# A change to a kernel

A Trainium2 kernel in raw Bass. Each change is traced through the code before it is run; then its result is given, and at the end why.

## The inputs

From the reference program:

~~~python
kernel_name = 'mk_sandwich_d1_jaxref_r8_baf5f8'
~~~

The reference program's inputs, by name, type and shape:

~~~text
L0_attn_x: float32 [4, 1024, 128]
L0_attn_w_qkv: float32 [384, 128]
L0_attn_w_out: float32 [128, 128]
L0_attn_sorf_signs: float32 [16, 4, 3, 64]
L0_attn_sorf_scales: float32 [16, 4, 64]
L0_ffn_gate_w: float32 [8, 128]
L0_ffn_gate_b: float32 [8]
L0_ffn_w1: float32 [8, 128, 512]
L0_ffn_b1: float32 [8, 512]
L0_ffn_w2: float32 [8, 512, 128]
L0_ffn_b2: float32 [8, 128]
~~~

## The kernel

This version passes the check below. Parts that the changes do not touch are left out, as marked.

~~~python
from contextlib import ExitStack
import numpy as np
import concourse.bass as bass
from concourse import mybir
F32 = mybir.dt.float32
F16 = mybir.dt.float16
I32 = mybir.dt.int32
U32 = mybir.dt.uint32
ALU = mybir.AluOpType
ACT = mybir.ActivationFunctionType
AX = mybir.AxisListType
P = 128
NC, L, E = 4, 1024, 128
NT = L // P
CH = 4
NH, D, M = 16, 8, 32
HG = P // M
NG = NH // HG
W = HG * (D + 1)
SP_ = 64
HALF = D // 2
GH = HG * HALF
SLOTS = 4
NX, HID = 8, 512
HC = HID // P
N = NC * L
TT = N // P
NB = (2 * N + NX * (P - 1)) // P
LN_EPS = 1e-5
DEN_EPS = 1e-6
CHUNKS = TT // CH
UN = 8
HB = 4
HOT = 4
ROUNDS = -(-(NB + 2) // UN)
def bc(ap, axis, n):
    shape = list(ap.shape)
    shape.insert(axis, n)
    return ap.unsqueeze(axis).to_broadcast(shape)
def sandwich_kernel(nc, x, wqk, wv, wo, sgn1, sgn2, sgn3, scl, gate_w, gate_b, w1, b1, w2, b2,
# ... lines 41 to 43 left out
    xn_d = nc.dram_tensor("xn_rows", (N, E), F32, kind="Internal").ap()
    y_d = nc.dram_tensor("y_rows", (2 * N + UN * P, E), F32, kind="Internal").ap()
    xn_v = xn_d.rearrange("(t p) e -> p t e", p=P)
    y_v = y_d[0:2 * N, :].rearrange("(t p) e -> p t e", p=P)
    with ExitStack() as ctx:
        def sb(name, shape, dt=F32):
            return ctx.enter_context(nc.sbuf_tensor(name, shape, dt))
        def sem(name):
            return ctx.enter_context(nc.semaphore(name))
        bank = [ctx.enter_context(nc.psum_tensor(f"bank{i}", [P, 512], F32)) for i in range(8)]
        T_BANK, V_BANK, Z_BANK, S_BANK = bank[0], bank[1], bank[2], bank[3]
        QK_BANK, PHI_BANK = bank[4:6], bank[6:8]
        RT_BANK = V_BANK, QK_BANK[0], V_BANK, QK_BANK[1]
        LAST_BANK = PHI_BANK[0]
# ... lines 58 to 104 left out
        x2T = sb("x2T", [P, 2, 512])
        w1_sb, w2_sb = sb("w1_sb", [P, NX, HID]), sb("w2_sb", [P, NX, HC, E])
        w1c = sb("w1c", [P, 2, HID])
        b1_sb, b1_all = sb("b1_sb", [64, P]), sb("b1_all", [P, P], F16)
        b1_h = sb("b1_h", [64, P], F16)
# ... lines 110 to 138 left out
        eb3, ebf, ebp = sb("eb3", [1, NB, NX]), sb("ebf", [1, NB]), sb("ebp", [1, UN * (ROUNDS + 1)])
        words_f, words_i = sb("words_f", [1, 2, ROUNDS + 1]), sb("words_i", [1, ROUNDS + 1], I32)
        next_i = sb("next_i", [1, ROUNDS], I32)
        ix = sb("ix", [P, 6, NB])
        idx = sb("idx", [P, 2, NB], U32)
        gat_i, sca_i = sb("gat_i", [P, UN], U32), sb("sca_i", [P, UN], U32)
        taken = [0]
        def carve(a, b, dt=F32):
            words = a * b * (1 if dt == F32 else 2) // (1 if dt == F32 else 4)
            flat = qphi[:, :, :].rearrange("p g l -> p (g l)")[:, taken[0]:taken[0] + words]
            taken[0] += words
            return (flat if dt == F32 else flat.bitcast(dt)).rearrange("p (a b) -> p a b", a=a)
        xg, xgT = carve(UN, E), carve(2, E)
        hid, y_sb = carve(2, HID), carve(UN, E)
        XG_BANK, H_BANK, Y_BANK = bank[0:2], bank[4:6], bank[6:8]
        IDX_BANK, RANK_BANK, TOTAL_BANK = bank[2], bank[4], bank[5]
# ... lines 155 to 157 left out
        s = {k: sem(k) for k in (
            "route_const", "sm_sub", "sm_exp", "masks", "ranked", "hot_ready", "hot_part", "hot_tile", "hot_used", "sel_ready", "bias_ready", "idx_done",
            "idx_ready", "eb_ready", "gi_ready", "si_ready", "xg_done", "xg_copied", "w1_ready", "h_done", "hid_ready",
            "y_done", "y_ready", "u_done", "f_var", "f_rstd", "f_norm",
            "o_ready", *(f"{k}_land{i}" for k in "gs" for i in range(UN)),
            "y_ld0", "y_ld1", "carried", "f_bias", "o_st",
# ... lines 164 to 172 left out
        S = type("Sems", (), s)
        block = ctx.enter_context(nc.Block())
        def drive(step):
            step(-1, False, False, True)
            step(0, False, True, True)
            return step
        @block.sync
        def _(sp):
# ... lines 181 to 197 left out
            for half in range(2):
                sp.dma_start(b2_sb[32 * half:32 * half + NX, :], b2).then_inc(S.ld_b, 16)
            sp.dma_start(w1_sb[:, :, :], w1.rearrange("x p f -> p x f")).then_inc(S.ld_w, 16)
            sp.dma_start(w2_sb[:, :, :, :], w2.rearrange("x (c p) o -> p x c o", p=P)).then_inc(S.ld_w, 16)
            def store(c, h):
                sp.wait_ge(S.xn2_ready, 2 * c + h + 1)
                sp.dma_start(xn_v[:, bass.ds(NT * c + CH * h, CH), :], xn2[:, h, :, :])\
                    .then_inc(S.xn_st1 if h else S.xn_st0, 16)
            def step(c, prev, cur, nxt):
                if prev:
                    store(c - 1, 0)
                    store(c - 1, 1)
# ... lines 210 to 216 left out
            def load(k, q):
                for half, dst in enumerate((y1, y2)):
                    sp.dma_start(dst[:, bass.ds(CH * k, CH), :], y_v[:, bass.ds(TT * half + CH * k, CH), :])\
                        .then_inc(S.y_ld1 if q else S.y_ld0, 16)
            load(0, 0)
# ... lines 222 to 226 left out
            with sp.Fori(0, CHUNKS) as k:
                sp.wait_ge(S.o_ready, k + 1)
                sp.dma_start(out_d[:, bass.ds(CH * k, CH), :], y2[:, bass.ds(CH * k, CH), :]).then_inc(S.o_st, 16)
            sp.wait_ge(S.o_st, 16 * CHUNKS)
        @block.gpsimd
        def _(pool):
            own = [0]
            def settle(ins):
                ins.then_inc(S.pool_own, 1)
                own[0] += 1
                pool.wait_ge(S.pool_own, own[0])
# ... lines 238 to 260 left out
            def selectors():
                pool.memset(sel2[:, :, :], 0.0)
                settle(pool.memset(sel1[:, :, :, :], 0.0))
                for half in range(2):
                    settle(pool.affine_select(out=sel1[:, :, :, :], in_=sel1[:, :, :, :], compare_op=ALU.not_equal,
                                              fill=1.0, base=-32 * half, channel_multiplier=1,
                                              pattern=[[-HC, NX], [-1, HC], [0, P]]))
                    ins = pool.affine_select(out=sel2[:, :, :], in_=sel2[:, :, :], compare_op=ALU.not_equal,
                                             fill=1.0, base=-32 * half, channel_multiplier=1,
                                             pattern=[[-1, NX], [0, P]])
                    settle(ins)
                pool.tensor_copy(carrier[0:1, 1:2], mhalf[0:1, 0:1]).then_inc(S.sel_ready, 1)
            def power(src, dst, h, have, value, done):
                pool.wait_ge(have, value)
                pool.tensor_tensor(dst[:, h, :], src[:, h, :], mhalf[:, :], ALU.pow).then_inc(done, 1)
            def add_rotated(c, p):
                pool.wait_ge(S.rope_read, 4 * c + p + 1)
                if p >= 2 or not (isinstance(c, int) and c == 0):
                    pool.wait_ge(S.rl_ready, 4 * c + p - 1)
                for h in range(2):
# ... lines 281 to 288 left out
            def rot_low(c, p):
                pool.wait_ge(S.rh_ready, 4 * c + p + 1)
                parts = rot4[:, 2 * p:2 * p + 2, :, :, :, :].rearrange("p t a g s x -> p (t a g) s x")
                pool.tensor_tensor(parts[:, :, 1, :], rot[:, p % 2, :].rearrange("p (b x) -> p b x", x=2 * GH),
                                   parts[:, :, 0, :], ALU.subtract).then_inc(S.rl_ready, 1)
            def add_x(c, h):
                pool.wait_ge(S.z_read, 2 * c + h + 1)
                pool.tensor_tensor(x2_sb[:, bass.ds(NT * c + CH * h, CH), :],
                                   x_sb[:, bass.ds(NT * c + CH * h, CH), :], z_sb[:, h, :, :],
                                   ALU.add).then_inc(S.x2_ready, 1)
            def scale_v(c, h):
                pool.wait_ge(S.e_ready, 2 * c + h + 1)
                pool.wait_ge(S.v_copied, 2 * c + h + 1)
                ts = slice(CH * h, CH * h + CH)
                pool.tensor_tensor(
                    vext[:, ts, :].rearrange("p t (h d) -> p (t h) d", d=D + 1)[:, :, 0:D],
                    v_sb[:, ts, :].rearrange("p t (h d) -> p (t h) d", d=D),
                    bc(ek[:, ts, :].rearrange("p t h -> p (t h)"), 2, D),
                    ALU.mult).then_inc(S.vext_ready, 1)
            def step(c, prev, cur, nxt):
                if prev:
                    power(zvp, zr, 0, S.z_var, 2 * c - 1, S.z_rstd)
                if nxt:
                    for h in range(2):
                        power(vpe, rstd, h, S.ln1_var, 2 * c + 3 + h, S.ln1_rstd)
                if isinstance(c, int) and c == 0:
                    route_constants()
                if prev:
# ... lines 317 to 352 left out
            def hot_tiles(m, q):
                pool.wait_ge(S.hot_ready, m + 1)
                at = slice(HOT * m, HOT * m + HOT) if isinstance(m, int) else bass.ds(HOT * m, HOT)
                pool.tensor_tensor(hot_b[:, q, :, 1, :], hot_a[:, q, :, :], bc(jtab[:, at], 2, NB), ALU.mult)\
                    .then_inc(S.hot_tile, 1)
            selectors()
# ... lines 359 to 361 left out
            def block_step(n, i):
                if i % 2:
                    return
                fixed = isinstance(n, int)
                gathers = [j for j in range(2) if not fixed or n + j < NB]
                scatters = [j for j in range(2) if not fixed or LAG <= n + j < NB + LAG]
                if gathers:
                    pool.wait_ge(S.gi_ready, n + gathers[-1] + 1)
                if scatters:
                    pool.wait_ge(S.y_ready, n + scatters[-1] - LAG + 1)
                if not (fixed and n == 0):
                    pool.wait_ge(S.carried, n)
                pool.tensor_tensor(carrier[0:1, 1:2], mhalf[0:1, 0:1], mhalf[0:1, 0:1], ALU.add)\
                    .then_inc(S.carried, 2)
                for j in gathers:
                    pool.indirect_dma_start(
                        out=xg[:, i + j, :], out_offset=None, in_=xn_d,
                        in_offset=bass.IndirectOffsetOnAxis(ap=gat_i[:, i + j:i + j + 1], axis=0))\
                        .then_inc(s[f"g_land{i + j}"], 16)
                for j in scatters:
                    k = (i + j - LAG) % UN
                    pool.indirect_dma_start(
                        out=y_d, out_offset=bass.IndirectOffsetOnAxis(ap=sca_i[:, k:k + 1], axis=0),
                        in_=y_sb[:, k, :], in_offset=None).then_inc(s[f"s_land{k}"], 16)
            rounds(pool, block_step, NB + LAG, 2 * UN)
            def power_f(k, q):
                pool.wait_ge(S.f_var, k + 1)
                pool.tensor_tensor(zr[:, q, :], zvp[:, q, :], mhalf[:, :], ALU.pow).then_inc(S.f_rstd, 1)
                pool.wait_ge(S.f_rstd, k + 1)
                pool.tensor_tensor(zb[:, q, :], zm[:, q, :], zr[:, q, :], ALU.mult).then_inc(S.f_bias, 1)
            def add_x2(k):
                pool.wait_ge(S.f_norm, k + 1)
                ts = bass.ds(CH * k, CH)
                pool.tensor_tensor(y2[:, ts, :], x2_sb[:, ts, :], y1[:, ts, :], ALU.add).then_inc(S.o_ready, 1)
            power_f(0, 0)
# ... lines 397 to 404 left out
        def _(act):
            def copy(src, dst, have, value, done):
                act.wait_ge(have, value)
                act.activation(dst, src, ACT.Copy).then_inc(done, 1)
            def features_k(c, t):
                act.wait_ge(S.pk_done, NT * c + t + 1)
                act.activation(kphi[:, t, :], PHI_BANK[t % 2][:, :], ACT.Exp).then_inc(S.ek_done, 1)
            def features_q(c, j):
                act.wait_ge(S.pq_done, 2 * NG * c + j + 1)
                h, g = j // NG, j % NG
                act.activation(qphi[:, g, 512 * h:512 * h + 512], PHI_BANK[j % 2][:, :],
                               ACT.Exp).then_inc(S.eq_done, 1)
            def square(c, p):
                act.wait_ge(S.rot_ready, 4 * c + p + 1)
                if p >= 2:
                    act.wait_ge(S.nrm_ready, 4 * c + p - 1)
                else:
                    if not (isinstance(c, int) and c == 0):
                        act.wait_ge(S.nrm_ready, 4 * c + p - 1)
                act.activation(sq[:, p % 2, :], rot[:, p % 2, :], ACT.Square).then_inc(S.sq_done, 1)
            def rot_high(c, p):
                act.wait_ge(S.rot_ready, 4 * c + p + 1)
                act.activation(rot4[:, 2 * p:2 * p + 2, :, :, 0:SLOTS:2, :].rearrange("p t a g s x -> p (t a g) s x"),
                               bc(rot[:, p % 2, :].rearrange("p (b x) -> p b x", x=2 * GH), 2, 2), ACT.Copy)\
                    .then_inc(S.rh_ready, 1)
            def factors(c, h):
                act.wait_ge(S.nrm_ready, 4 * c + 2 * h + 2)
                ts = slice(CH * h, CH * h + CH)
                act.activation(eq_all[:, bass.ds(NT * c + CH * h, CH), :], nrm[:, ts, 0, :], ACT.Exp, scale=-0.5)
                act.activation(vext[:, ts, :].rearrange("p t (h d) -> p t h d", d=D + 1)[:, :, :, D],
                               nrm[:, ts, 1, :], ACT.Exp, scale=-0.5)
                act.activation(ek[:, ts, :], nrm[:, ts, 1, :], ACT.Exp, scale=-0.5).then_inc(S.e_ready, 1)
            def copy_rot(c, p, q):
                act.wait_ge(S.rt_done, 8 * c + 4 * q + p + 1)
                act.activation((qT if q else kT)[:, :, 2 * P * p:2 * P * p + 2 * P],
                               RT_BANK[p][:, :].bitcast(F16).rearrange("p (g t) -> p g t", g=NG), ACT.Copy)\
                    .then_inc(S.rt_copied, 1)
            def copy_v(c, h):
                copy(V_BANK[:, :], v_sb[:, CH * h:CH * h + CH, :].rearrange("p t f -> p (t f)"),
                     S.v_done, 2 * c + h + 1, S.v_copied)
# ... lines 445 to 513 left out
            def hot_parts(m, q):
                act.wait_ge(S.hot_ready, m + 1)
                act.activation(hot_b[:, q, :, 0, :], hot_a[:, q, :, :], ACT.Copy, scale=part1[:, 0:1])\
                    .then_inc(S.hot_part, 1)
            act.wait_ge(S.route_const, 1)
            hot_groups(act, hot_parts)
            def block_step(n, i):
                if not (isinstance(n, int) and (n < 1 or n > NB)):
                    act.wait_ge(S.h_done, n)
                    act.activation(hid[:, (i - 1) % 2, :], H_BANK[(i - 1) % 2][:, :], ACT.Relu)\
                        .then_inc(S.hid_ready, 1)
                if isinstance(n, int) and n == 5:
                    act.wait_ge(S.sm_sub, 1)
                    act.activation(expo, prob, ACT.Exp).then_inc(S.sm_exp, 1)
            rounds(act, block_step, NB + 2, UN)
            def weigh(k, q):
                act.wait_ge(S.y_ld1 if q else S.y_ld0, 16 * (k - q) + 32)
                for t in range(CH):
                    at = bass.ds(CH * k + t, 1)
                    ins = act.activation(tile(y1, at), tile(y1, at), ACT.Copy, scale=gates[:, 0, at])
                ins.then_inc(S.u_done, 1)
            def normalise(k, q):
                act.wait_ge(S.f_bias, k + 1)
                for t in range(CH):
                    at = bass.ds(CH * k + t, 1)
                    ins = act.activation(tile(y1, at), tile(y2, at), ACT.Identity, scale=zr[:, q, t:t + 1],
                                         bias=zb[:, q, t:t + 1])
                ins.then_inc(S.f_norm, 1)
# ... lines 542 to 550 left out
        def _(pe):
            pe.wait_ge(S.pool_const, 1)
            def transposes(dst, tiles, done):
                for i, src in enumerate(tiles):
                    ins = pe.transpose(dst[:, P * i:P * i + P], src, ident[:, :])
                ins.then_inc(done, 1)
            def x_transposes(c, h):
                pe.wait_ge(S.xn_ready, 2 * c + h + 1)
                transposes(T_BANK if h else V_BANK, [xn[:, CH * h + t, :] for t in range(CH)], S.xt_done)
            def project(c, p):
                pe.wait_ge(S.xt_copied, 2 * c + p // 2 + 1)
                if p >= 2 or not (isinstance(c, int) and c == 0):
                    pe.wait_ge(S.rope_read, 4 * c + p - 1)
                for t in (2 * p, 2 * p + 1):
                    ins = pe.matmul(QK_BANK[p % 2][:, 2 * E * (t % 2):2 * E * (t % 2 + 1)],
                                    xT[:, P * t:P * t + P], wqk_sb[:, :], start=True, stop=True)
                ins.then_inc(S.qk_done, 1)
            def project_v(c, h):
                if h:
                    pe.wait_ge(S.v_copied, 2 * c + 1)
                for t in range(CH):
                    ins = pe.matmul(V_BANK[:, E * t:E * t + E], xT[:, P * (CH * h + t):P * (CH * h + t) + P],
                                    wv_sb[:, :], start=True, stop=True)
                ins.then_inc(S.v_done, 1)
            def rot_transposes(c, p, q):
                dst = RT_BANK[p][:, :].bitcast(F16)
                for g in range(NG):
                    for t in range(2):
                        at = 2 * P * g + P * t
                        ins = pe.transpose(dst[:, at:at + P],
                                           rot4[:, 2 * p + t, 1 - q, g, :, :].rearrange("p s x -> p (s x)"),
                                           ident16[:, :])
                ins.then_inc(S.rt_done, 1)
            def phi_k(c, t):
                for g in range(NG):
                    ins = pe.matmul(PHI_BANK[t % 2][:, P * g:P * g + P], kT[:, g, P * t:P * t + P], sorf[:, g, :],
                                    start=True, stop=True, skip_group_check=True)
                ins.then_inc(S.pk_done, 1)
            def sums(c, t):
                pe.wait_ge(S.ek_done, NT * c + t + 1)
                if t % CH == 0:
                    pe.wait_ge(S.vext_ready, 2 * c + t // CH + 1)
                if t == 0 and not (isinstance(c, int) and c == 0):
                    pe.wait_ge(S.s_ready, c)
                    if not (isinstance(c, int) and c == 1):
                        pe.wait_ge(S.lg_read, 2 * c - 2)
                for g in range(NG):
# ... lines 598 to 602 left out
            def phi_q(c, j):
                if j < 2:
                    pe.wait_ge(S.ek_done, NT * c + NT - 1 + j)
                else:
                    pe.wait_ge(S.eq_done, 2 * NG * c + j - 1)
                h, g = j // NG, j % NG
                pe.matmul(PHI_BANK[j % 2][:, :], sorf[:, g, :], qT[:, g, 512 * h:512 * h + 512],
                          start=True, stop=True).then_inc(S.pq_done, 1)
# ... lines 611 to 624 left out
            def att_transposes(c, h):
                pe.wait_ge(S.nu_read, 4 * c + 2 * h + 2)
                transposes(T_BANK, [att[:, CH * h + t, :] for t in range(CH)], S.at_done)
            def out_project(c, h, dst=Z_BANK):
                pe.wait_ge(S.at_copied, 2 * c + h + 1)
                for t in range(CH):
                    ins = pe.matmul(dst[:, E * t:E * t + E], attT[:, h, P * t:P * t + P], wo_sb[:, :],
                                    start=True, stop=True)
                ins.then_inc(S.z_done, 1)
            def second_transform():
                pe.wait_ge(S.u_ready, 1)
                pe.matmul(PHI_BANK[0][0:SP_, 0:P], had_sb[:, :], u2[:, :], start=True, stop=True)\
                    .then_inc(S.t2_done, 1)
            def third_transform():
                pe.wait_ge(S.u_ready, 2)
                for g in range(NG):
                    ins = pe.matmul(PHI_BANK[1][:, M * g:M * g + M],
                                    u3[:, g, :, :, :].rearrange("p s h x -> p (s h x)"),
                                    had_sb[:, 0:M], start=True, stop=True, skip_group_check=True)
                ins.then_inc(S.t3_done, 1)
            def x2_transposes(c, h):
                pe.wait_ge(S.xn2_ready, 2 * c + h + 1)
                transposes(T_BANK, [xn2[:, h, t, :] for t in range(CH)], S.x2t_done)
            def logits(c, h):
                pe.wait_ge(S.x2t_copied, 2 * c + h + 1)
                for t in range(CH):
                    ins = pe.matmul((S_BANK if h else Z_BANK)[:, NX * t:NX * t + NX], x2T[:, h, P * t:P * t + P], gw_sb[:, :],
                                    start=True, stop=True)
                ins.then_inc(S.lg_done, 1)
            def step(c, prev, cur, nxt):
                for t in range(NT):
# ... lines 656 to 678 left out
                    if nxt and t == 5:
# ... lines 680 to 682 left out
                        x_transposes(c + 1, 1)
                        if not cur:
                            second_transform()
                            pe.wait_ge(S.ld_proj, 32)
# ... lines 687 to 692 left out
                        if j == 0:
                            pe.wait_ge(S.rt_copied, 8 * c + 8)
                        phi_q(c, j)
                        if j < 2:
                            sums(c, NT - 2 + j)
                    if nxt and j == 0:
                        project_v(c + 1, 0)
                    if prev and j == 0:
                        if nxt:
                            pe.wait_ge(S.xt_copied, 2 * c + 4)
                        x2_transposes(c - 1, 0)
                    if nxt and j == 2:
                        project(c + 1, 2)
                    if prev and j == 3:
                        pe.wait_ge(S.z_read, 2 * c if cur else 2 * c - 1)
                        logits(c - 1, 0)
                    if nxt and j == 4:
                        project(c + 1, 3)
                        project_v(c + 1, 1)
                if cur:
                    outputs(c, 0)
                    outputs(c, 1)
                if prev:
                    pe.wait_ge(S.x2t_copied, 2 * c - 1)
                    x2_transposes(c - 1, 1)
                if nxt:
                    pe.wait_ge(S.rl_ready, 4 * c + 5)
                    pe.wait_ge(S.v_copied, 2 * c + 4)
                    rot_transposes(c + 1, 0, 0)
                if cur:
                    outputs(c, 2)
                if nxt:
                    pe.wait_ge(S.rope_read, 4 * c + 7)
                    pe.wait_ge(S.rl_ready, 4 * c + 6)
                    rot_transposes(c + 1, 1, 0)
                    if not cur:
                        third_transform()
                if cur:
                    outputs(c, 3)
                    if prev:
                        pe.wait_ge(S.x2t_copied, 2 * c)
                    att_transposes(c, 0)
                if nxt:
                    pe.wait_ge(S.rt_copied, 8 * c + 9)
                    pe.wait_ge(S.rl_ready, 4 * c + 7)
                    rot_transposes(c + 1, 2, 0)
                if prev:
                    logits(c - 1, 1)
                if cur:
                    if prev:
                        pe.wait_ge(S.lg_read, 2 * c - 1)
                    else:
                        pe.wait_ge(S.ld_gate, 64)
                    out_project(c, 0)
                if nxt:
                    pe.wait_ge(S.rope_read, 4 * c + 8)
                    pe.wait_ge(S.rl_ready, 4 * c + 8)
                    rot_transposes(c + 1, 3, 0)
            step(-1, False, False, True)
            pe.wait_ge(S.sorf_ready, 1)
            step(0, False, True, True)
            with pe.Fori(1, NC - 1) as c:
                step(c, True, True, True)
            step(NC - 1, True, True, False)
            step(NC, True, False, False)
            pe.wait_ge(S.masks, 1)
            pe.wait_ge(S.route_const, 1)
            pe.matmul(RANK_BANK[:, 0:TT * NX], tri16[:, :], mask16[:, :], start=True, stop=True)
            pe.matmul(TOTAL_BANK[:, 0:TT * NX], ones16[:, :], mask16[:, :], start=True, stop=True).then_inc(S.ranked, 1)
            def place(m, q):
                pe.wait_ge(S.hot_part, m + 1)
                pe.wait_ge(S.hot_tile, m + 1)
                for i in range(HOT):
                    ins = pe.matmul(IDX_BANK[:, 0:2 * NB], hot_r[:, q, i, :],
                                    hot_b[:, q, i, :, :].rearrange("p c b -> p (c b)"),
                                    start=(isinstance(m, int) and m + i == 0), stop=False, skip_group_check=True)
                ins.then_inc(S.hot_used, 1)
            hot_groups(pe, place)
            def gather_transposes(b, i):
                q = i % 2
                pe.wait_ge(s[f"g_land{i}"], landed(b, i))
                pe.transpose(XG_BANK[q][:, 0:E], xg[:, i, :], ident[:, :]).then_inc(S.xg_done, 1)
            def hidden(b, q, e):
                pe.wait_ge(S.xg_copied, b + 1)
                pe.wait_ge(S.w1_ready, b + 1)
                pe.matmul(H_BANK[q][:, :], b1_all[:, :],
                          sel1[:, bass.ds(e, 1), :, :].rearrange("p o c t -> p (o c t)"),
                          start=True, stop=False, skip_group_check=True)
                for c in range(HC):
                    dst = H_BANK[q][:, P * c:P * c + P]
                    ins = pe.matmul(dst, w1c[:, q, P * c:P * c + P],
                                    xgT[:, q, :], start=False, stop=True, skip_group_check=True)
                ins.then_inc(S.h_done, 1)
            def output(b, q, e, between):
                pe.wait_ge(S.hid_ready, b + 1)
                dst = Y_BANK[q]
                for c in range(HC):
                    pe.matmul(dst[:, 0:E], hid[:, q, P * c:P * c + P],
                              w2_sb[:, bass.ds(e, 1), c, :].rearrange("p o f -> p (o f)"),
                              start=(c == 0), stop=False, skip_group_check=True)
                    if c == 0:
                        between()
                pe.matmul(dst[:, 0:E], sel2[:, bass.ds(e, 1), :].rearrange("p o t -> p (o t)"), b2_all[:, :],
                          start=False, stop=True, skip_group_check=True).then_inc(S.y_done, 1)
            pe.wait_ge(S.eb_ready, 1)
            pe.wait_ge(S.sel_ready, 1)
            pe.wait_ge(S.bias_ready, 1)
            pe.wait_ge(S.ld_w, 32)
            expert_of, word = {}, []
            def unpack(k):
                if k <= UN:
                    expert_of[k - 2] = pe.snap((word[0] >> (3 * k)) & (NX - 1))
            def block_step(n, i):
                if not (isinstance(n, int) and n >= NB):
                    gather_transposes(n, i)
                if not (isinstance(n, int) and (n < 1 or n > NB)):
                    hidden(n - 1, (i - 1) % 2, expert_of[i - 1])
                if not (isinstance(n, int) and n < 2):
                    output(n - 2, i % 2, expert_of[i - 2], lambda: unpack(i + 2))
                else:
                    unpack(i + 2)
            def expert_round(n, count):
                at = slice(n // UN, n // UN + 1) if isinstance(n, int) else bass.ds(n // UN, 1)
                _, word[:] = nc.values_load_multi_w_load_instructions(
                    words_i[0:1, at], engines=(pe.engine,), min_val=0, max_val=NX ** (UN + 1) - 1)
                for k in range(2):
                    unpack(k)
            rounds(pe, block_step, NB + 2, UN, expert_round)
        @block.vector
        def _(dve):
            done = [0]
            base = [0]
            def mark(ins):
                ins.then_inc(S.dve_done, 1)
                done[0] += 1
            def settle():
                dve.wait_ge(S.dve_done, base[0] + done[0])
            def statistics(tiles, st, m, v, h, ready, minus_mean=None):
                for t, src in enumerate(tiles):
                    ins = dve.bn_stats(st[:, h, t, :], src)
                mark(ins)
                settle()
                if minus_mean is None:
                    dve.tensor_copy(carrier[:, 0:1], mhalf[:, 0:1])
                for t in range(CH):
                    ins = dve.bn_aggr(m[:, h, t, :], st[:, h, t, :])
                mark(ins)
                settle()
                if minus_mean is not None:
                    dve.tensor_scalar(minus_mean[:, h, :], m[:, h, :, 0], -1.0, None, ALU.mult)
                dve.tensor_scalar(v[:, h, :], m[:, h, :, 1], LN_EPS, None, ALU.add).then_inc(ready, 1)
            def normalise(dst, src, m, r, h, finished):
                for t in range(CH):
                    ins = dve.tensor_scalar(dst[t], src[t], m[:, h, t, 0:1], r[:, h, t:t + 1],
                                            ALU.subtract, ALU.mult)
                ins.then_inc(finished, 1)
            def x_tiles(c, h):
                return [x_sb[:, bass.ds(NT * c + CH * h + t, 1), :].rearrange("p o e -> p (o e)")
                        for t in range(CH)]
            def rope(c, p):
                dve.wait_ge(S.qk_done, 4 * c + p + 1)
                if p >= 2:
                    dve.wait_ge(S.rot_ready, 4 * c + p - 1)
                elif not (isinstance(c, int) and c == 0):
                    dve.wait_ge(S.rot_ready, 4 * c + p - 1)
                qk = QK_BANK[p % 2]
                dve.tensor_tensor(rc[:, p % 2, :].rearrange("p (t r i) -> p t r i", t=2, i=HALF),
                                  qk[:, :].rearrange("p (t r i) -> p t r i", t=2, i=HALF),
                                  bc(cos_sb[:, 2 * p:2 * p + 2, :], 2, 2 * E // HALF), ALU.mult)
                for h in range(2):
                    dst, src = (b.rearrange("p (t a h f) -> p t a h f", t=2, a=2, h=2)[:, :, :, k]
                                for b, k in ((rs_[:, p % 2, :], h), (qk[:, :], 1 - h)))
                    ins = dve.tensor_tensor(dst, src, bc(sin_sb[:, 2 * p:2 * p + 2, h, :], 2, 2), ALU.mult)
                ins.then_inc(S.rope_read, 1)
            def squares(c, p):
                dve.wait_ge(S.sq_done, 4 * c + p + 1)
                dve.tensor_reduce(
                    nrm[:, 2 * p:2 * p + 2, :, :].rearrange("p t a (g h) -> p (t a g) h", g=NG),
                    sq[:, p % 2, :].rearrange("p (b s h i) -> p b h s i", s=2, h=HG, i=HALF),
                    AX.XY, ALU.add).then_inc(S.nrm_ready, 1)
            def mask_sums(c):
                dve.wait_ge(S.s_done, c + 1)
                dve.tensor_tensor(s_sb[:, :].rearrange("p (g w) -> p g w", g=NG)[:, :, 0:W],
                                  S_BANK[:, 0:NG * W].rearrange("p (g w) -> p g w", g=NG),
                                  bc(sm_sb[:, :], 1, NG), ALU.mult).then_inc(S.s_ready, 1)
            def divide(c, n):
                dve.wait_ge(S.nu_done, 4 * c + n + 1)
                nu = PHI_BANK[n % 2][:, 0:2 * NG * W].rearrange("p (t h d) -> p t h d", t=2, d=D + 1)
                eqs = eq_all[:, bass.ds(NT * c + 2 * n, 2), :]
                d0, d1, d2, d3 = (den[:, n % 2, k, :, :] for k in range(4))
                mark(dve.scalar_tensor_tensor(out=d0, in0=nu[:, :, :, D], scalar=1.0 / M, in1=eqs,
                                              op0=ALU.mult, op1=ALU.mult))
                settle()
                mark(dve.tensor_scalar(d1, d0, DEN_EPS, None, ALU.max))
                settle()
                mark(dve.reciprocal(d2, d1))
                settle()
                mark(dve.scalar_tensor_tensor(out=d3, in0=d2, scalar=1.0 / M, in1=eqs,
                                              op0=ALU.mult, op1=ALU.mult))
                settle()
                dve.tensor_tensor(
                    att[:, 2 * n:2 * n + 2, :].rearrange("p t (h d) -> p (t h) d", d=D),
                    nu.rearrange("p t h d -> p (t h) d")[:, :, 0:D],
                    bc(d3.rearrange("p t h -> p (t h)"), 2, D), ALU.mult).then_inc(S.nu_read, 1)
            def z_statistics(c, h, src=Z_BANK):
                dve.wait_ge(S.z_done, 2 * c + h + 1)
                statistics([src[:, E * t:E * t + E] for t in range(CH)], zst, zmv, zvp, h, S.z_var)
            def z_normalise(c, h, src=Z_BANK):
                dve.wait_ge(S.z_rstd, 2 * c + h + 1)
                normalise([z_sb[:, h, t, :] for t in range(CH)], [src[:, E * t:E * t + E] for t in range(CH)],
                          zmv, zr, h, S.z_read)
            def x2_tiles(c, h):
                return [x2_sb[:, bass.ds(NT * c + CH * h + t, 1), :].rearrange("p o e -> p (o e)")
                        for t in range(CH)]
            def y_statistics(c, h):
                dve.wait_ge(S.x2_ready, 2 * c + h + 1)
                statistics(x2_tiles(c, h), yst, ymv, yvp, h, S.y_var)
            def y_normalise(c, h):
                dve.wait_ge(S.y_rstd, 2 * c + h + 1)
                if not (isinstance(c, int) and c == 0):
                    dve.wait_ge(S.xn_st1 if h else S.xn_st0, 16 * c)
                normalise([xn2[:, h, t, :] for t in range(CH)], x2_tiles(c, h), ymv, yr, h, S.xn2_ready)
            def read_logits(c, h):
                dve.wait_ge(S.lg_done, 2 * c + h + 1)
                dve.tensor_tensor(logit[:, bass.ds(NT * c + CH * h, CH), :],
                                  (S_BANK if h else Z_BANK)[:, 0:NX * CH].rearrange("p (t e) -> p t e", e=NX),
                                  bc(gb_sb[:, :], 1, CH), ALU.add).then_inc(S.lg_read, 1)
# ... lines 920 to 979 left out
            def by_head(ap):
                return ap.rearrange("k (s h i) -> k s h i", s=2, i=HALF)
# ... lines 982 to 1017 left out
            squares(0, 3)
            dve.wait_ge(S.ld_gate, 64)
            dve.wait_ge(S.x_rest, 16)
            step(0, False, True, True)
            base[0], done[0] = done[0], 0
            start = base[0]
            with dve.Fori(1, NC - 1) as c:
                base[0] = start + (c - 1) * MARKS
                step(c, True, True, True)
                assert done[0] == MARKS, done[0]
            base[0], done[0] = start + (NC - 2) * MARKS, 0
            step(NC - 1, True, True, False)
            halves = (0, Z_BANK), (1, LAST_BANK)
            for h, src in halves:
                z_statistics(NC - 1, h, src)
            for h, src in halves:
                z_normalise(NC - 1, h, src)
            for h, _ in halves:
                y_statistics(NC - 1, h)
            for h, _ in halves:
                y_normalise(NC - 1, h)
            dve.wait_ge(S.ld_b, 64)
            dve.wait_ge(S.route_const, 1)
            for src, high, dst in ((b1_sb, b1_h, b1_all), (b2_sb, b2_h, b2_all)):
                mark(dve.tensor_copy(high[:, :], src[:, :]))
                settle()
                dve.tensor_copy(dst[0:32, :], src[0:32, :])
                ins = dve.tensor_tensor(dst[32:64, :], src[32:64, :], high[32:64, :], ALU.subtract)
            ins.then_inc(S.bias_ready, 1)
            for h, _ in halves:
                read_logits(NC - 1, h)
            def link(ins):
                mark(ins)
                settle()
            def choose(src, one, k):
                link(dve.tensor_reduce(red[:, k, :], src, AX.X, ALU.max))
                link(dve.tensor_tensor(tokens(hit), src, bc(red[:, k, :], 2, NX), ALU.is_equal))
                link(dve.tensor_tensor(tokens(cand), tokens(hit), bc(tie[:, :], 1, TT), ALU.mult))
                link(dve.tensor_reduce(red[:, 2 + k, :], tokens(cand), AX.X, ALU.max))
                link(dve.tensor_tensor(tokens(one), tokens(cand), bc(red[:, 2 + k, :], 2, NX), ALU.is_equal))
            dve.wait_ge(S.route_const, 1)
            dve.wait_ge(S.lg_read, 2 * NC)
            lg = logit[:, :, :]
            pr, ex = tokens(prob), tokens(expo)
            choose(lg, one1, 0)
            link(dve.scalar_tensor_tensor(out=prob2, in0=one1, scalar=-FAR,
                                          in1=lg.rearrange("p t e -> p (t e)"), op0=ALU.mult, op1=ALU.add))
            choose(tokens(prob2), one2, 1)
            dve.tensor_tensor(mask16[:, :], one1, one2, ALU.add).then_inc(S.masks, 1)
            dve.wait_ge(S.ranked, 1)
            link(dve.tensor_copy(experts(tot), TOTAL_BANK[:, 0:TT * NX].rearrange("p (t e) -> p e t", e=NX)))
            link(dve.tensor_tensor_scan(cum, fresh[:, :], tot, 0.0, ALU.mult, ALU.add))
            dve.tensor_copy(count[:, :], experts(cum)[:, :, TT - 1])
            link(dve.tensor_tensor(excl, cum, tot, ALU.subtract))
            link(dve.tensor_tensor(experts(cmp8), bc(count[:, :], 2, TT), bc(steps128[:, :], 1, NX), ALU.is_gt))
            link(dve.tensor_reduce(nblk[:, :], experts(cmp8), AX.X, ALU.add))
            link(dve.tensor_tensor_scan(bend[:, :], ones8[:, :], nblk[:, :], 0.0, ALU.mult, ALU.add))
            link(dve.tensor_tensor(nblk[:, :], bend[:, :], nblk[:, :], ALU.subtract))
            link(dve.scalar_tensor_tensor(out=experts(cmp8), in0=bc(nblk[:, :], 2, TT), scalar=float(P),
                                          in1=experts(excl), op0=ALU.mult, op1=ALU.add))
            link(dve.tensor_tensor(tokens(slot3), RANK_BANK[:, 0:TT * NX].rearrange("p (t e) -> p t e", e=NX),
                                   cmp8.rearrange("p (e t) -> p t e", e=NX), ALU.add))
            for k, one in enumerate((one1, one2)):
                link(dve.tensor_tensor(hit, one, slot3, ALU.mult))
                link(dve.tensor_reduce(slots[:, k, :], tokens(hit), AX.X, ALU.add))
            link(dve.tensor_copy(slot_i[:, :, :], slots[:, :, :]))
            dve.tensor_scalar(blk_i[:, :, :], slot_i[:, :, :], 7, None, ALU.arith_shift_right)
            link(dve.tensor_scalar(row_i[:, :, :], slot_i[:, :, :], P - 1, None, ALU.bitwise_and))
            dve.tensor_copy(blk[:, :], blk_i[:, :, :].rearrange("p k t -> p (k t)"))
            link(dve.tensor_copy(row[:, :], row_i[:, :, :].rearrange("p k t -> p (k t)")))
            def make_hot(m, q):
                if not (isinstance(m, int) and m < HB):
                    dve.wait_ge(S.hot_used, m - HB + 1)
                at = slice(HOT * m, HOT * m + HOT) if isinstance(m, int) else bass.ds(HOT * m, HOT)
                dve.tensor_tensor(hot_a[:, q, :, :], bc(iota_b[:, :], 1, HOT), bc(blk[:, at], 2, NB), ALU.is_equal)
                ins = dve.tensor_tensor(hot_r[:, q, :, :], bc(iota_r[:, :], 1, HOT), bc(row[:, at], 2, P),
                                        ALU.is_equal)
                ins.then_inc(S.hot_ready, 1)
            hot_groups(dve, make_hot)
            dve.wait_ge(S.hot_used, 2 * TT // HOT)
            v, w, a, b_, c_, d_ = (ix[:, i, :] for i in range(6))
            link(dve.tensor_copy(w, IDX_BANK[:, 0:NB]))
            link(dve.scalar_tensor_tensor(out=v, in0=IDX_BANK[:, NB:2 * NB], scalar=float(P), in1=w,
                                          op0=ALU.mult, op1=ALU.add))
            dve.tensor_scalar(a, v, float(N), float(N), ALU.is_gt, ALU.mult)
            link(dve.scalar_tensor_tensor(out=b_, in0=v, scalar=1.0, in1=spare[:, 0:NB],
                                          op0=ALU.is_lt, op1=ALU.mult))
            dve.tensor_tensor(c_, v, a, ALU.subtract)
            link(dve.tensor_tensor(d_, v, b_, ALU.add))
            dve.tensor_scalar(idx[:, 0, :], c_, -1.0, 0.0, ALU.add, ALU.max)
            link(dve.tensor_scalar(idx[:, 1, :], d_, -1.0, None, ALU.add))
            word = []
            def expert_word(n, count):
                at = slice(n // UN, n // UN + 1) if isinstance(n, int) else bass.ds(n // UN, 1)
                _, word[:] = nc.values_load_multi_w_load_instructions(
                    words_i[0:1, at], engines=(dve.engine,), min_val=0, max_val=NX ** (UN + 1) - 1)
            def block_step(n, i):
                q = i % 2
                if not (isinstance(n, int) and (n < 1 or n > NB)):
                    e = dve.snap((word[0] >> (3 * (i + 1))) & (NX - 1))
                    dve.tensor_copy(w1c[:, 1 - q, :], w1_sb[:, bass.ds(e, 1), :].rearrange("p o f -> p (o f)"))\
                        .then_inc(S.w1_ready, 1)
                if not (isinstance(n, int) and n >= NB):
                    dve.wait_ge(S.xg_done, n + 1)
                    dve.tensor_copy(xgT[:, q, :], XG_BANK[q][:, 0:E]).then_inc(S.xg_copied, 1)
                    if not (isinstance(n, int) and n >= NB - UN):
                        next_rows(bass.ds(n + UN, 1), i)
                if not (isinstance(n, int) and n < 2):
                    dve.wait_ge(S.y_done, n - 1)
                    k = (i - 2) % UN
                    if not (isinstance(n, int) and n < UN + 2):
                        dve.wait_ge(s[f"s_land{k}"], scattered(n - 2, k))
                    dve.tensor_copy(sca_i[:, k:k + 1], idx[:, 1, bass.ds(n - 2, 1)])
                    dve.tensor_copy(y_sb[:, k, :], Y_BANK[q][:, 0:E]).then_inc(S.y_ready, 1)
                if isinstance(n, int):
                    softmax(n)
            def softmax(n):
                if n == 3:
                    dve.tensor_tensor(pr, lg, bc(red[:, 0, :], 2, NX), ALU.subtract).then_inc(S.sm_sub, 1)
                if n == 6:
                    dve.wait_ge(S.sm_exp, 1)
                    link(dve.tensor_reduce(red[:, 4, :], ex, AX.X, ALU.add))
                    link(dve.reciprocal(red[:, 5, :], red[:, 4, :]))
                if n == 7:
                    mark(dve.tensor_tensor(pr, ex, bc(red[:, 5, :], 2, NX), ALU.mult))
                if n == 8:
                    settle()
                if n in (8, 9):
                    k = n - 8
                    link(dve.tensor_tensor(hit, (one1, one2)[k], prob, ALU.mult))
                    link(dve.tensor_reduce(gates[:, k, :], tokens(hit), AX.X, ALU.add))
            def next_rows(at, i):
                dve.tensor_copy(gat_i[:, i:i + 1], idx[:, 0, at]).then_inc(S.gi_ready, 1)
            for b in range(UN):
                next_rows(slice(b, b + 1), b)
            link(dve.tensor_tensor(eb3[:, :, :], bc(iota_bf[:, :], 2, NX), bc(bend[0:1, :], 1, NB), ALU.is_ge))
            link(dve.tensor_reduce(ebf[:, :], eb3[:, :, :], AX.X, ALU.add))
            link(dve.tensor_scalar(ebp[:, 2:NB + 2], ebf[:, :], float(NX - 1), None, ALU.min))
            of_round = [ebp[:, k:k + UN * ROUNDS + 1:UN] for k in range(UN)]
            words = of_round[UN - 1]
            for k in range(UN - 2, -1, -1):
                part = words_f[:, k % 2, :]
                link(dve.scalar_tensor_tensor(out=part, in0=words, scalar=float(NX), in1=of_round[k],
                                              op0=ALU.mult, op1=ALU.add))
                words = part
            link(dve.tensor_copy(words_i[:, :], words))
            link(dve.tensor_scalar(next_i[:, :], words_i[:, 1:], NX - 1, 3 * UN, ALU.bitwise_and,
                                   ALU.logical_shift_left))
            dve.tensor_tensor(words_i[:, 0:ROUNDS], words_i[:, 0:ROUNDS], next_i[:, :], ALU.bitwise_or)\
                .then_inc(S.eb_ready, 1)
            dve.wait_ge(S.eb_ready, 1)
            dve.wait_ge(S.ld_w, 32)
            rounds(dve, block_step, NB + 2, 2 * UN, expert_word)
            def combine(k, q):
                dve.wait_ge(S.u_done, k + 1)
                for t in range(CH):
                    at = slice(CH * k + t, CH * k + t + 1)
                    ins = dve.scalar_tensor_tensor(out=tile(y2, at), in0=tile(y2, at), scalar=gates[:, 1, at],
                                                   in1=tile(y1, at), op0=ALU.mult, op1=ALU.add)
                mark(ins)
                settle()
                if k >= 2:
                    dve.wait_ge(S.f_bias, k - 1)
                statistics([tile(y2, slice(CH * k + t, CH * k + t + 1)) for t in range(CH)], zst, zmv, zvp, q,
                           S.f_var, zm)
            for k in range(CHUNKS):
                combine(k, k % 2)
MARKS = 28
FAR = 1e30
LAG = 8
def tile(t, at):
    return t[:, at, :].rearrange("p o e -> p (o e)")
def hot_groups(engine, group):
    for m in range(HB):
        group(m, m)
    with engine.Fori(1, 2 * TT // HOT // HB) as k:
        for q in range(HB):
            group(HB * k + q, q)
def rounds(engine, step, end, head, before=None):
    loops = (NB - UN) // UN
    for start in range(0, head, UN):
        if before:
            before(start, UN)
        for i in range(UN):
            step(start + i, i)
    with engine.Fori(head // UN, loops) as k:
        m = UN * k
        if before:
            before(m, UN)
        for i in range(UN):
            step(m + i, i)
    for start in range(UN * loops, end, UN):
        count = min(UN, end - start)
        if before:
            before(start, count)
        for i in range(count):
            step(start + i, i)
def landed(b, i):
    return (b - i) * (16 // UN) + 16
def scattered(b, i):
    return (b - i) * (16 // UN)
def _constants():
    had = np.ones((1, 1), np.float32)
    while had.shape[0] < SP_:
        had = np.block([[had, had], [had, -had]]).astype(np.float32)
    rows = np.arange(P)
    half, head, i = rows // (P // 2), rows // HALF % NH, rows % HALF
    hadp = np.ascontiguousarray(had[:, 2 * i + half])
    hmask = ((rows // HALF % HG)[:, None] == np.arange(HG)).astype(np.float32)
    smask = (rows[:, None] // M == np.arange(W) // (D + 1)).astype(np.float32)
    freqs = (np.float32(10000.0) ** (-np.arange(0, D, 2, dtype=np.float32) / np.float32(D))).astype(np.float32)
    ang = np.maximum(np.arange(L, dtype=np.float32) - 1, 0)[:, None] * freqs
    cos, sin = np.cos(ang), np.sin(ang)
    sint = np.stack([np.tile(-sin, (1, NH)), np.tile(sin, (1, NH))], axis=1)
    def tiles(a):
        return np.ascontiguousarray(a.reshape(NT, P, *a.shape[1:]).swapaxes(0, 1).astype(np.float32))
    return dict(had=had, hadp=hadp, hmask=hmask, smask=smask, cost=tiles(cos), sint=tiles(sint))
def kernel(L0_attn_x, L0_attn_w_qkv, L0_attn_w_out, L0_attn_sorf_signs, L0_attn_sorf_scales,
           L0_ffn_gate_w, L0_ffn_gate_b, L0_ffn_w1, L0_ffn_b1, L0_ffn_w2, L0_ffn_b2):
    import concourse.bacc as bacc
    from concourse.bass_utils import run_bass_kernel_spmd
    a = {k: np.asarray(v) for k, v in dict(
        x=L0_attn_x, qkv=L0_attn_w_qkv, wo=L0_attn_w_out, signs=L0_attn_sorf_signs,
        scales=L0_attn_sorf_scales, gate_w=L0_ffn_gate_w, gate_b=L0_ffn_gate_b, w1=L0_ffn_w1,
        b1=L0_ffn_b1, w2=L0_ffn_w2, b2=L0_ffn_b2).items()}
    qk = a["qkv"][:2 * E].reshape(2, NH, HALF, 2, E).transpose(4, 0, 3, 1, 2).reshape(E, 2 * E)
    signs = a["signs"][:, 0]
    arrays = dict(
        x=a["x"].reshape(N, E), wqk=qk, wv=a["qkv"][2 * E:].T, wo=a["wo"].T,
        sgn1=signs[:, 0, :D].reshape(NH, HALF, 2).transpose(2, 0, 1).reshape(1, P),
        sgn2=signs[:, 1].T, sgn3=signs[:, 2].T, scl=a["scales"][:, 0, :M].reshape(1, NH * M),
        gate_w=a["gate_w"].T, gate_b=a["gate_b"].reshape(1, NX), w1=a["w1"],
        b1=a["b1"], w2=a["w2"], b2=a["b2"], **_constants())
    nc = bacc.Bacc("TRN2", target_bir_lowering=False, num_devices=1)
    named = {f"in_{k}": np.ascontiguousarray(v) for k, v in arrays.items()}
    args = [nc.dram_tensor(k, v.shape, mybir.dt.from_np(v.dtype), kind="ExternalInput").ap()
            for k, v in named.items()]
    out = nc.dram_tensor("out", (N, E), F32, kind="ExternalOutput").ap()
    sandwich_kernel(nc, *args, out)
    got = run_bass_kernel_spmd(nc, [named], core_ids=[0])
    return got.results[0]["out"].reshape(NC, L, E)
~~~

## The check

Each version is built for the chip and then run in the instruction-level simulator with its race detector on. The run must end, and the outputs must be finite and agree with the reference within bounds. A version can fail by a data race, a semaphore race, a deadlock, NaN or inf, wrong values, a read of memory that it has not written, or a refusal by the build. The simulator fills memory that was never written with NaN and refuses most reads of bytes that still belong to an earlier tile.

## Change 1, to the kernel above

~~~diff
--- before.py
+++ after.py
@@ -814,7 +814,7 @@
             def expert_round(n, count):
                 at = slice(n // UN, n // UN + 1) if isinstance(n, int) else bass.ds(n // UN, 1)
                 _, word[:] = nc.values_load_multi_w_load_instructions(
-                    words_i[0:1, at], engines=(pe.engine,), min_val=0, max_val=NX ** (UN + 1) - 1)
+                    words_i[0:1, at], engines=(pe.engine,), min_val=0, max_val=NX ** (UN + 2) - 1)
                 for k in range(2):
                     unpack(k)
             rounds(pe, block_step, NB + 2, UN, expert_round)
@@ -1110,16 +1110,15 @@
             def expert_word(n, count):
                 at = slice(n // UN, n // UN + 1) if isinstance(n, int) else bass.ds(n // UN, 1)
                 _, word[:] = nc.values_load_multi_w_load_instructions(
-                    words_i[0:1, at], engines=(dve.engine,), min_val=0, max_val=NX ** (UN + 1) - 1)
+                    words_i[0:1, at], engines=(dve.engine,), min_val=0, max_val=NX ** (UN + 2) - 1)
             def block_step(n, i):
                 q = i % 2
-                if not (isinstance(n, int) and (n < 1 or n > NB)):
-                    e = dve.snap((word[0] >> (3 * (i + 1))) & (NX - 1))
-                    dve.tensor_copy(w1c[:, 1 - q, :], w1_sb[:, bass.ds(e, 1), :].rearrange("p o f -> p (o f)"))\
-                        .then_inc(S.w1_ready, 1)
                 if not (isinstance(n, int) and n >= NB):
                     dve.wait_ge(S.xg_done, n + 1)
                     dve.tensor_copy(xgT[:, q, :], XG_BANK[q][:, 0:E]).then_inc(S.xg_copied, 1)
+                    e = dve.snap((word[0] >> (3 * (i + 2))) & (NX - 1))
+                    dve.tensor_copy(w1c[:, q, :], w1_sb[:, bass.ds(e, 1), :].rearrange("p o f -> p (o f)"))\
+                        .then_inc(S.w1_ready, 1)
                     if not (isinstance(n, int) and n >= NB - UN):
                         next_rows(bass.ds(n + UN, 1), i)
                 if not (isinstance(n, int) and n < 2):
@@ -1161,7 +1160,7 @@
                                               op0=ALU.mult, op1=ALU.add))
                 words = part
             link(dve.tensor_copy(words_i[:, :], words))
-            link(dve.tensor_scalar(next_i[:, :], words_i[:, 1:], NX - 1, 3 * UN, ALU.bitwise_and,
+            link(dve.tensor_scalar(next_i[:, :], words_i[:, 1:], NX * NX - 1, 3 * UN, ALU.bitwise_and,
                                    ALU.logical_shift_left))
             dve.tensor_tensor(words_i[:, 0:ROUNDS], words_i[:, 0:ROUNDS], next_i[:, :], ALU.bitwise_or)\
                 .then_inc(S.eb_ready, 1)
~~~

### Trace

1. The diff, in order.
 - PE `expert_round`: `max_val` of the `words_i` load goes from 8^9-1 to 8^10-1.
 - DVE `expert_word`: the same bound.
 - DVE `block_step`: the copy of an expert's rows from `w1_sb` into `w1c` leaves the head of step n (slot `1 - q`, digit i+1, 1 <= n <= NB). It moves behind the `xgT` copy (slot `q`, digit i+2, n < NB), still incrementing `w1_ready`.
 - `next_i`: the mask goes from 7 to 63, with the same shift of 24.

2. Constants. NB = (8192 + 8*127)//128 = 9208//128 = 71. ROUNDS = ceil(73/8) = 10. `loops` = 63//8 = 7. DVE runs steps 0-15 unrolled, 16-55 in the loop, 56-72 unrolled. PE runs 0-7, then 8-55, then 56-72.

3. Does digit i+2 name block n? `ebp[:, 2:NB + 2]` puts block b at index b+2, and digit k of word r is `ebp[8r+k]`, which is block 8r+k-2. With n = 8r+i, digit i+2 is block n. At i=6 and i=7 that means digits 8 and 9, which must come from the following word.

4. Are digits 8 and 9 present? `next_i` takes word r+1 & 63, which is its digits 0 and 1, shifted by 24, and `bitwise_or` places them in bits 24-29. For n=63 (r=7, i=7), digit 9 is `ebp[65]`, block 63. For n=70 (r=8, i=6), digit 8 is `ebp[72]`, block 70. Both are right.

5. Is the arithmetic exact? The eight base digits stay below 2^24 in fp32. The mask, shift and or run on int32; the Trainium skill's page on DVE scalar operands and raw-bit mode states that logical shifts and AND/OR are exact on the 32-bit lane. 63<<24 is below 2^30, so the sign bit stays clear.

6. Do the load bounds cover the value? The largest word is 2^30-1 = 8^10-1, equal to the new bound on both engines. The mask `& (NX - 1)` keeps e in 0..7 for `w1_sb[:, bass.ds(e, 1), :]`. PE's `unpack` stops at k=8 and masks too, so the extra digit does not disturb `expert_of`.

7. Does the slot match the reader? `hidden(n - 1, (i - 1) % 2, ...)` reads block b from slot b%2. DVE now writes block n to q = i%2 = n%2, since rounds start at multiples of 8. Block 0 goes to slot 0, block 1 to slot 1, block 70 to slot 0. They match.

8. Does `w1_ready` still count correctly? Increments now come at n = 0..70, 71 of them, and block b's copy makes it b+1. `pe.wait_ge(S.w1_ready, b + 1)` therefore waits for exactly that copy. The old range 1..71 also gave 71.

9. Can DVE overwrite a slot that PE still reads? At step n, slot q held block n-2, read by `hidden(n-2)` in PE step n-1. PE then runs `output(n-3)` and, in step n, `gather_transposes(n)`, which raises `xg_done` to n+1. DVE passes `dve.wait_ge(S.xg_done, n + 1)` before the new copy. The Trainium skill's TensorE page says MATMULs start and complete in program order, so that increment follows the reads of `hidden(n-2)`. For n=2: transposing block 2 comes after `hidden(0)`. For n=70: after `hidden(68)`. No wait was removed with the old lines, and the moved copy sits behind this one.

10. Could LDWEIGHTS read `w1c` too early? `hidden` waits on `w1_ready` before its matmuls, and the producing copy itself carries the increment. The first copy, at n=0, also follows `dve.wait_ge(S.ld_w, 32)` and the `eb_ready` wait, so both sources are written.

11. Does the new order close a cycle? PE step n transposes block n, then `hidden(n-1)` needs `w1_ready` >= n and `xg_copied` >= n, both supplied by DVE step n-1. DVE step n waits only for the transpose ahead of that, then for `y_done` n-1 from `output(n-2)`, which follows `hidden(n-1)`. At n=0 only `xg_done` >= 1 is needed. At n=71 and 72 DVE makes no copy and PE still needs only block 70's copy. The chain goes forward.

12. Neighbours. The `xgT` copy and the `w1c` copy touch different tensors. `next_rows` still follows the `xg_done` wait, and `settle` counts only `dve_done`, which this copy does not increment. The moved operand stays an fp32 SBUF-to-SBUF `tensor_copy`.

13. Weighing. The riskiest access is the earlier overwrite of `w1c[:, q, :]`; `dve.wait_ge(S.xg_done, n + 1)` closes it. Digits, bounds and counts agree at both ends, so a pass is forecast. What remains is the builder's handling of the wider loaded word.

Verdict before the run: it passes the check (chance of passing: 92 in 100).

### Result

The version failed with a data race.

~~~text
PsumBankConflict: PSUM bank conflict (core 0): PE WRITE(bank6) and the earlier DVE READ(bank6) both use PSUM bank 6, partitions 0-31, and nothing orders them: the earlier instruction is DVE instruction #958 and engine PE is only synchronized with DVE instructions through #956.
Prior Instruction I-6359 : DVE TensorCopy out=[dt.float32@qphi_set+2816:[[4096, 128], [1, 128]]] in=[dt.float32@bank6_set:[[512, 128], [1, 128]]]  update:S[y_ready]++1
Current Instruction I-4408 :  PE Matmult out=[dt.float32@bank6_set:[[512, 128], [1, 128]]] in=[dt.float32@w2_sb_set:R[PE_tmp_4406][[4096, 128], [1, 128]], dt.float32@qphi_set+1280:[[4096, 128], [1, 128]]] start_tensor_calc=True stop_tensor_calc=False tile_size=(128, 128) tile_position=(0, 0) 
~~~

## Trying a fix

The message pairs a PE matmul writing bank6 (`Y_BANK[0]`, `hid` slot 0) with DVE #958, the copy into `y_sb` that reads bank6; PE is synchronized only through #956. The offset 2816 is 2304 + 4*128, so k=4 and i=6, which fits DVE step 70 reading block 68. PE step 72 runs `output(70)` with no `hidden` before it, since n > NB. Its last DVE wait was in `hidden(70)`, `w1_ready` >= 71. Formerly DVE step 71 supplied that increment, after step 70's read; the moved `w1c` copy supplies it in step 70, before the read. Earlier blocks stay covered by the `hidden` preceding each `output`. PE needs `y_ready` >= 69, block 68's own count, before `output(70)`. Waiting there keeps the moved copy intact; another bank or the old copy position would not.

~~~diff
--- before.py
+++ after.py
@@ -786,4 +786,6 @@
             def output(b, q, e, between):
                 pe.wait_ge(S.hid_ready, b + 1)
+                if isinstance(b, int) and b == NB - 1:
+                    pe.wait_ge(S.y_ready, b - 1)
                 dst = Y_BANK[q]
                 for c in range(HC):
~~~

The copy of block 68 raises `y_ready` to 69, so the new wait puts the bank6 read before `output(70)`. It needs only `output(68)` and older scatters, so no cycle arises. Later `y_ready` increments come from DVE after the counted ones, so they cannot upset the wait. `output(69)` is covered by `hidden(70)`, whose wait follows DVE step 69. The remaining risk is a second ordering that the same change weakened in left-out lines. Chance of passing: 93 in 100.

The patched version passed the check.

The run confirms that ordering `output(70)` after block 68's read suffices for the check; the patched version was not run on a chip. It cures the fault, adds one wait, and keeps the moved copy. "another bank or the old copy position would not" is half false: another bank leaves the copy moved. "It needs only `output(68)` and older scatters" omits DVE step 70's wait for `xg_done` >= 71; PE raises that count in `gather_transposes(70)`, ahead of `output(68)`, so there is still no cycle.

## Why change 1 failed

The rule, from the message and the Trainium skill's PSUM page, is that a PE write and a DVE read of one bank and quadrant must be ordered. Before the change, the `w1_ready` increment at the head of DVE step 71 followed the read of the bank, and PE waited for it one step before its write. After the change the increment comes in DVE step 70, ahead of that read, and PE waits for nothing later from DVE before `output(70)`.

A run of the failing version on a chip could fail: that page reports `PSUM_COLLISION` and wrong data when the accesses overlap. Nothing excludes that here.

The trace in hindsight. Step 9 holds for `w1c` but stopped short: "No wait was removed with the old lines" is literally true, yet it treated the `w1_ready` wait as guarding `w1c` alone. Its increment also published every earlier DVE read, the `y_sb` copy from `Y_BANK` included. The move weakened the wait although its count stayed at 71, as step 8 found.

Step 11 came close. It noted that "At n=71 and 72 DVE makes no copy" and followed `y_done`, but only to look for a cycle. Its "waits only for" is false: DVE step 6 also waits on `sm_exp`, and from n=10 on, DVE step n waits on `s_land{k}` as well, ahead of the `y_sb` copy. No step asked what keeps `output(b)` from overwriting the bank before block b-2 is read. PE's `block_step` at n=72 calls `output` alone, so following the last trip would have exposed it.

Step 13 therefore named the wrong riskiest access, and left only the builder's handling of the wider word as a doubt. The arithmetic of steps 3 to 7 recounts correctly.

To carry over. When an instruction that increments a semaphore moves earlier on its engine, list the instructions that it used to follow and now precedes, which waits on that semaphore used to cover, PSUM reads included, and check the drain steps where the other per-block waits have already stopped.
